# A change to a kernel

A Trainium2 kernel in raw Bass. Each change is traced through the code before it is run; then its result is given, and at the end why.

## The inputs

From the reference program:

~~~python
kernel_name = 'mk_vit_tower_cls_d2_tok_img768_r4_f303fc'
~~~

The reference program's inputs, by name, type and shape:

~~~text
x: float32 [64, 3, 84, 84]
cls_tok: float32 [1, 1, 192]
L0_tok_stem_w: float32 [96, 3, 4, 4]
L0_tok_stem_b: float32 [96]
L0_tok_bn1_g: float32 [96]
L0_tok_bn1_b: float32 [96]
L0_tok_bn1_m: float32 [96]
L0_tok_bn1_v: float32 [96]
L0_tok_off_w: float32 [32, 96, 4, 4]
L0_tok_off_b: float32 [32]
L0_tok_dcn_w: float32 [192, 96, 4, 4]
L0_tok_dcn_b: float32 [192]
L0_tok_bn2_g: float32 [192]
L0_tok_bn2_b: float32 [192]
L0_tok_bn2_m: float32 [192]
L0_tok_bn2_v: float32 [192]
L0_attn_qkv_weight: float32 [576, 192]
L0_attn_proj_weight: float32 [192, 192]
L0_ffn_w1: float32 [768, 192]
L0_ffn_b1: float32 [768]
L0_ffn_alpha_w1: float32 [768]
L0_ffn_alpha_a1: float32 [192]
L0_ffn_w2: float32 [192, 768]
L0_ffn_b2: float32 [192]
L0_ffn_alpha_w2: float32 [192]
L0_ffn_alpha_a2: float32 [768]
L1_attn_qkv_w: float32 [576, 192]
L1_attn_qkv_b: float32 [576]
L1_attn_out_w: float32 [192, 192]
L1_attn_out_b: float32 [192]
L1_attn_rel_pos_emb: float32 [33, 16]
L1_ffn_Ws: float32 [192, 8]
L1_ffn_bs: float32 [8]
L1_ffn_W1: float32 [8, 192, 768]
L1_ffn_b1: float32 [8, 768]
L1_ffn_W2: float32 [8, 768, 192]
L1_ffn_b2: float32 [8, 192]
~~~

## The kernel

This version passes the check below. Parts that the changes do not touch are left out, as marked.

~~~python
import numpy as np
import concourse.bass as bass
from concourse import mybir
from contextlib import ExitStack
F32 = mybir.dt.float32
BF16 = mybir.dt.bfloat16
U32 = mybir.dt.uint32
I32 = mybir.dt.int32
ALU = mybir.AluOpType
ACT = mybir.ActivationFunctionType
AX = mybir.AxisListType
B, CIN, IMG = 64, 3, 84
KP = 4
G1 = IMG // KP
PIX = G1 * G1
G2 = (G1 - KP) // KP + 1
POS = G2 * G2
TOK = POS + 1
TAPS = KP * KP
C1, D = 96, 192
IPT = 4
NT = B // IPT
TT = IPT * TOK
TP = IPT * POS
PK = 111
NK = 4
PIXP = NK * PK
H, DH = 12, 16
KC = 96
FF, FM = 768, 6
E = 8
NREL, MAXREL = 2 * TOK - 1, 16
NS = (B * TOK + E * 127) // 128
R_H, R_P, R_ID, ROW = D, 2 * D, 2 * D + 1, 2 * D + 2
EPS = 1e-5
SLOPE = 0.01
MAGIC = 12582912.0
def view(ap, dims, off=0, whole=False):
    return bass.AP(ap.tensor, ap.offset + off, ([] if whole else [list(ap.ap[0])]) + [list(d) for d in dims])
def build(nc, io, out, debug_stage=None):
    ctx = ExitStack()
    with ctx:
        def sb(name, shape, dt=F32, scope=ctx):
            return scope.enter_context(nc.sbuf_tensor(name, shape, dt))
        def sem(name):
            return ctx.enter_context(nc.semaphore(name))
        psum = ctx.enter_context(nc.psum_tensor("psum", [128, 8, 512], F32))
# ... lines 48 to 118 left out
        eb2 = sb("eb2", [1, E, D])
        mxT = [sb(f"mxT{u}", [KC + 1, 2, TT]) for u in range(2)]
        xgT = [sb(f"xgT{u}", [KC + 1, 2, 128]) for u in range(2)]
        blk = ExitStack()
        a2 = lambda name, shape, dt=F32: [sb(f"{name}{u}", shape, dt, scope=blk) for u in range(2)]
        stat = a2("stat", [TT, 6])
        mv = a2("mv", [TT, 2])
        rstd = a2("rstd", [TT, 1])
        xn = a2("xn", [TT, D])
        xT = a2("xT", [KC + 1, 2, TT])
# ... lines 129 to 220 left out
        out_done = sem("out_done")
        names = ("quant_in kcp_ready ke_ready blk_const cw vz_clear hr_ready exp1_ready wc wt_in moe_in ms_small attn_par quant_pool quant_dve ln_raw ln_stat ln_eps ln_rstd ln_norm xT_tr xT_evac "
                 "qk_ready v_ready v_evac sq_ready hv_ready "
                 "qx_ready kx_ready qT_tr kT_ready qT_evac s_ready se_ready sr_ready smax_ready sc_ready "
# ... lines 225 to 230 left out
        S = {k: sem(k) for k in names}
# ... lines 232 to 235 left out
        TG = IPT + TAPS
# ... lines 237 to 246 left out
        NPAR = len(small) + 1 + IPT
# ... lines 248 to 250 left out
        NW = len(weights)
# ... lines 252 to 254 left out
        NL = len(late) + 2
        NQ = IPT * (TOK * H * NREL)
        scr = nc.dram_tensor("rel_scratch", [NT, NQ], F32).ap()
        xs = nc.dram_tensor("slots_in", [NS * 128, ROW], F32).ap()
        def bcast(name, dst):
            src = io[name]
            if src.shape[0] == 1 and dst.shape[0] > 1:
                n = int(np.prod(src.shape))
                return bass.AP(src.tensor, 0, [[0, dst.shape[0]], [1, n]])
            return src
        def has(t):
            return not isinstance(t, int) or 0 <= t < NT
        def before(t, n):
            return isinstance(t, int) and t < n
        def pipelined(eng, body):
            for t in range(-4, 2):
                body(t, t % 2)
            with eng.Fori(2, NT - 5, 2) as t0:
                for u in range(2):
                    body(t0 + u, u)
            for t in range(NT - 4, NT):
                body(t, t % 2)
        block = ctx.enter_context(nc.Block())
        def load_x(eng, t, u):
            for r in range(2):
                eng.dma_start(xcol[u][64 * r + 1:64 * r + 49, :, :], io["xcol"][bass.ds(t, 1), r, :, :, :]).then_inc(x_in[u], 16)
# ... lines 281 to 304 left out
            sp.wait_ge(stem_ready, IPT * (NT - 3) + IPT)
            load_x(sp, NT - 1, 1)
            for dst, name in weights:
                sp.dma_start(dst[:], bcast(name, dst)).then_inc(S["wt_in"], 16)
            sp.dma_start(xs.rearrange("(j p) d -> j p d", p=128),
                         bass.AP(io["empty"].tensor, 0, [[0, NS], [ROW, 128], [1, ROW]])).then_inc(S["rows_in"], 16)
            sp.wait_ge(h0_ready, NT)
            sp.wait_ge(S["quant_pool"], 8)
            for dst, name in late:
                sp.dma_start(dst[:], bcast(name, dst)).then_inc(S["attn_par"], 16)
            for u in range(2):
                sp.dma_start(ke[u][:, :, TOK:], io["rel_emb"]).then_inc(S["attn_par"], 16)
            for dst, name in ((w1, "e_w1"), (w2, "e_w2"), (eb2, "e_b2")):
                sp.dma_start(dst[:], io[name]).then_inc(S["moe_in"], 16)
            with sp.Fori(0, NT - 1, 2) as t0:
                for u in range(2):
                    t = t0 + u
                    sp.wait_ge(S["se_ready"], t + 1)
                    sp.dma_start(view(scr[bass.ds(t, 1), :], [[H * NREL, TT], [NREL, H], [1, NREL]], whole=True),
                                 view(se[u][:], [[TOK + NREL, H], [1, NREL]], TOK)).then_inc(qr_out[u], 16)
                    sp.wait_ge(qr_out[u], 8 * t0 + 16)
                    for i in range(IPT):
                        sp.dma_start(rel[u][TOK * i:TOK * i + TOK, :, :],
                                     view(scr[bass.ds(t, 1), :], [[H * NREL - 1, TOK], [NREL, H], [1, TOK]],
                                          i * TOK * H * NREL + TOK - 1, whole=True)).then_inc(rel_in[u], 16)
            sp.wait_ge(S["scat_done"], 16 * NT)
            for q in range(4):
                sp.dma_start(xg[q][:], xs[128 * q:128 * q + 128, :]).then_inc(xg_in[q], 16)
            with sp.Fori(0, NS - 7, 4) as j0:
                for q in range(4):
                    sp.wait_ge(S["y_evac"], j0 + q + 3)
                    sp.dma_start(xg[q][:], xs[bass.ds((j0 + q + 4) * 128, 128), :]).then_inc(xg_in[q], 16)
            for q in range(4):
                sp.wait_ge(y_out[q], 16 * (NS // 4))
        @block.gpsimd
        def _(pool):
            g = nc.gpsimd
            g.memset(clsmat[:], 0.0).then_inc(pool_const, 1)
            g.memset(eps[:], EPS).then_inc(pool_const, 1)
            g.memset(mhalf[:], -0.5).then_inc(pool_const, 1)
            g.memset(samp[:, :, :, 0:1], 0.0).then_inc(pool_const, 1)
            for i in range(4):
                g.memset(wmap[i][:, PIX:PIXP], 0.0).then_inc(pool_const, 1)
            pool.wait_ge(S["quant_dve"], 4)
            c = S["quant_pool"]
            for n, (raw, al, q) in enumerate(((raw1, view(alw1[:], [[0, 2], [1, FF]]), wq1),
                                              (raw2, view(alw2[:], [[0, FM], [1, D]]), wq2))):
                g.tensor_tensor(raw[:], raw[:], al, ALU.mult).then_inc(c, 1)
                pool.wait_ge(c, 4 * n + 1)
                g.tensor_scalar(raw[:], raw[:], -8.0, 7.0, ALU.max, ALU.min).then_inc(c, 1)
                pool.wait_ge(c, 4 * n + 2)
                g.tensor_scalar(raw[:], raw[:], MAGIC, None, ALU.add).then_inc(c, 1)
                pool.wait_ge(c, 4 * n + 3)
                g.tensor_scalar(q[:], raw[:], -MAGIC, None, ALU.add).then_inc(c, 1)
            g.memset(ones[:], 1.0).then_inc(S["ms_small"], 1)
            pool.wait_ge(S["ms_small"], 1)
            def ln_root(i, t, u, mvt, rst):
                n = i * NT + t + 1
                pool.wait_ge(S["ln_stat"], n)
                g.tensor_tensor(rst[u][:], mvt[u][:, 1:2], eps[:TT, 0:1], ALU.add).then_inc(S["ln_eps"], 1)
                pool.wait_ge(S["ln_eps"], n)
                g.tensor_tensor(rst[u][:], rst[u][:], mhalf[:TT, 0:1], ALU.pow).then_inc(S["ln_rstd"], 1)
            pool.wait_ge(h0_ready, NT)
            for u in range(2):
                g.memset(xT[u][KC:KC + 1, :, :], 1.0).then_inc(S["ms_small"], 1)
                g.memset(oT[u][KC:KC + 1, :, :], 1.0).then_inc(S["ms_small"], 1)
                g.memset(mxT[u][KC:KC + 1, :, :], 1.0).then_inc(S["ms_small"], 1)
                g.memset(xgT[u][KC:KC + 1, :, :], 1.0).then_inc(S["ms_small"], 1)
            pool.wait_ge(S["ms_small"], 9)
            pool.wait_ge(S["wt_in"], 16 * NW)
            def attention(l):
                with pool.Fori(0, NT - 1, 2) as t0:
                    for u in range(2):
                        ln_root(2 * l, t0 + u, u, mv, rstd)
                    if l == 0:
                        for u in range(2):
                            n = t0 + u + 1
                            pool.wait_ge(S["hv_ready"], n)
                            g.tensor_tensor(hvar[u][:], hvar[u][:], epsdh[:], ALU.add).then_inc(S["hv_eps"], 1)
                            pool.wait_ge(S["hv_eps"], n)
                            g.tensor_tensor(hvar[u][:], hvar[u][:], mhalf[:TT, 0:2 * H], ALU.pow).then_inc(S["hrstd_ready"], 1)
                            pool.wait_ge(S["hrstd_ready"], n)
                            g.tensor_tensor(qmask[u][:], view(hvar[u][:], [[1, 2 * H], [0, IPT]]),
                                            view(maskdh[:], [[0, 2 * H], [1, IPT]]), ALU.mult).then_inc(S["qmask_ready"], 1)
                    for u in range(2):
                        n = l * NT + t0 + u + 1
                        if l == 0:
                            pool.wait_ge(S["qmask_ready"], n)
                        pool.wait_ge(S["cen_ready"], n)
                        m = (bmask if l else qmask[u])
                        g.tensor_tensor(kx[u], view(cen[u][:, H, :], [[DH, H], [0, IPT], [1, DH]]),
                                        view(m[:, H, :], [[IPT, H], [1, IPT], [0, DH]]), ALU.mult).then_inc(S["kx_ready"], 1)
            for u in range(2):
                g.memset(vz[u][:], 0.0).then_inc(S["vz_clear"], 1)
            pool.wait_ge(S["vz_clear"], 2)
            for u in range(2):
                g.memset(view(vz[u][:, 0, 64:], [[4 * 128, 3], [128 + DH, 4], [1, DH]]), 1.0).then_inc(S["vz_clear"], 1)
            def roots0(t, u):
                if has(t + 4):
                    ln_root(0, t + 4, u, mv, rstd)
            pipelined(pool, roots0)
            def ffn_root(t):
                if t < NT:
                    pool.wait_ge(S["f_stat"], t + 1)
                    g.tensor_tensor(frs[:, t, :], fmv[:, t, 1:2], eps[:TT, 0:1], ALU.add).then_inc(S["f_eps"], 1)
                    pool.wait_ge(S["f_eps"], t + 1)
                    g.tensor_tensor(frs[:, t, :], frs[:, t, :], mhalf[:TT, 0:1], ALU.pow).then_inc(S["f_root"], 1)
            def add_bias(t):
                pool.wait_ge(S["f_norm"], t + 1)
                g.tensor_tensor(h[:, t, :], h[:, t, :], fb2[:], ALU.add).then_inc(S["hb_ready"], 1)
            ffn_root(0)
            for t in range(IPT):
                ffn_root(t + 1)
                add_bias(t)
            pool.wait_ge(S["hattn_ready"], NT)
            for u in range(2):
                g.memset(vz[u][:], 0.0).then_inc(S["vz_clear"], 1)
            for c in range(NT // IPT + 1):
                for t in range(IPT * c, IPT * c + IPT):
                    if c > 0:
                        pool.wait_ge(S["f2_scaled"], t - IPT + 1)
                        pool.wait_ge(S["hb_ready"], t - IPT + 1)
                        g.tensor_tensor(h[:, t - IPT, :], h[:, t - IPT, :], f2[t % 2][:], ALU.add).then_inc(S["hffn_ready"], 1)
                    if t + IPT < NT:
                        ffn_root(t + IPT + 1)
                        add_bias(t + IPT)
            pool.wait_ge(S["attn_par"], 16 * NL)
            def spread_keys(t, u):
                pool.wait_ge(S["kcp_ready"], t + 1)
                g.tensor_tensor(kx[u], view(kcp[u][:], [[DH, H], [0, IPT], [1, DH]]),
                                view(bmask[:], [[IPT, H], [1, IPT], [0, DH]]), ALU.mult).then_inc(S["kx_ready"], 1)
            def roots1(t, u):
                if has(t + 4):
                    ln_root(1, t + 4, u, mv, rstd)
                if has(t + 3):
                    spread_keys(t + 3, 1 - u)
            pipelined(pool, roots1)
            pool.wait_ge(S["hattn_ready"], 2 * NT)
            g.tensor_copy(mrow[:, :, R_H:R_H + D], h[:]).then_inc(S["rows_ready"], 1)
            g.tensor_copy(mrow[:, :, R_ID].bitcast(U32), tokid[:]).then_inc(S["rows_ready"], 1)
            pool.wait_ge(S["slot_ready"], 1)
            pool.wait_ge(S["pmax_ready"], 1)
            pool.wait_ge(S["mxn_ready"], NT)
            pool.wait_ge(S["rows_ready"], 2)
            pool.wait_ge(S["rows_in"], 16)
            for t in range(NT):
                g.indirect_dma_start(out=xs, out_offset=bass.IndirectOffsetOnAxis(ap=slot[:, t:t + 1], axis=0),
                                     in_=mrow[:, t, :], in_offset=None).then_inc(S["scat_done"], 16)
            for j in range(NS):
                q = j % 4
                pool.wait_ge(S["y_evac"], j + 3)
                g.indirect_dma_start(out=out.rearrange("b n d -> (b n) d"),
                                     out_offset=bass.IndirectOffsetOnAxis(ap=yrow[q][:], axis=0),
                                     in_=yo[q][:], in_offset=None, bounds_check=B * TOK - 1,
                                     oob_is_err=False).then_inc(y_out[q], 16)
        @block.tensor
        def _(pe):
            mm = nc.tensor.matmul
            def stem(t, u, c, first=False):
                if c == 0:
                    pe.wait_ge(x_in[u], 32 if first else 16 * (t - u) + 32)
                if not (first and c == 0):
                    pe.wait_ge(hpix_ready, IPT * t + 2 * c)
                for k in range(NK):
                    for r in range(2):
                        m = mm(stem_ps[r][:PK, k * C1:(k + 1) * C1], xcol[u][64 * r:64 * r + 49, c, k * PK:(k + 1) * PK],
                               wstem[64 * r:64 * r + 49, :], start=True, stop=True)
                        if k == NK - 1:
                            m.then_inc(stem_ready, 1)
            def turn_stem(t, u, b, first=False):
                pe.wait_ge(hpix_ready, IPT * t + b + 1)
                if not (first and b < 2):
                    pe.wait_ge(tr_evac, TG * t + b - 1)
                for k in range(NK):
                    m = nc.tensor.transpose(bank[b % 2][:C1, k * PK:(k + 1) * PK], hpix[u][:, b, k, :], ident[:PK, :PK])
                m.then_inc(tr_ready, 1)
            def offsets(t):
                pe.wait_ge(tr_evac, TG * t + IPT)
                for k in range(TAPS):
                    at = (k // KP) * G1 + k % KP
                    m = mm(off_ps, woff[:, k, :], view(hch[:, 0, :], [[PIXP, IPT], [KP * G1, G2], [KP, G2]], at),
                           start=(k == 0), stop=(k == TAPS - 1))
                m.then_inc(off_ready, 1)
            def turn_offsets(t):
                pe.wait_ge(off_evac, t + 1)
                mm(offT_ps, offsb[:], ident[:2 * TAPS, :2 * TAPS], start=True, stop=True).then_inc(offT_ready, 1)
            def turn_map(t, k):
                pe.wait_ge(wmap_ready, TAPS * t + k + 1)
                pe.wait_ge(tr_evac, TG * t + IPT + k - 1)
                for j in range(NK):
                    m = nc.tensor.transpose(bank[k % 2][:PK, j * TP:(j + 1) * TP],
                                            wmap[k % 4][:, j * PK:(j + 1) * PK], ident[:TP, :TP])
                m.then_inc(tr_ready, 1)
            def sample(t, u, b, k0, k1):
                if k0 == 0 and not (isinstance(t, int) and t == 0 and b < 2):
                    pe.wait_ge(samp_evac, IPT * t + b - 1)
                for k in range(k0, k1):
                    m = mm(samp_ps[b % 2][:C1, 0:TAPS * POS], hpix[u][:, b, k, :],
                           wmapT[u][:, k, :, b * POS:(b + 1) * POS], start=(k == 0), stop=(k == NK - 1))
                if k1 == NK:
                    m.then_inc(samp_ready, 1)
            def tile(t, u, nxt):
                n, un = t + 1, 1 - u
                if nxt:
                    stem(n, un, 0)
                pe.wait_ge(tr_evac, TG * t + TG)
                sample(t, u, 0, 0, 2)
                if nxt:
                    stem(n, un, 1)
                sample(t, u, 0, 2, 4)
                if nxt:
                    turn_stem(n, un, 0)
                    turn_stem(n, un, 1)
                sample(t, u, 1, 0, 2)
                if nxt:
                    turn_stem(n, un, 2)
                    turn_stem(n, un, 3)
                sample(t, u, 1, 2, 4)
                if nxt:
                    offsets(n)
                sample(t, u, 2, 0, 1)
                if nxt:
                    turn_offsets(n)
                sample(t, u, 2, 1, 4)
                sample(t, u, 3, 0, 3)
                if nxt:
                    turn_map(n, 0)
                sample(t, u, 3, 3, 4)
                if nxt:
                    turn_map(n, 1)
                pe.wait_ge(samp_evac, IPT * t + IPT)
                for k in range(TAPS):
                    mm(dcn_ps, view(samp[:, k, 0, 0:1], [[1, TT]]), wdcn[:, k, :], start=(k == 0), stop=False)
                    if nxt and k < TAPS - 2:
                        turn_map(n, k + 2)
                mm(dcn_ps, notcls[:], shift2[:], start=False, stop=True).then_inc(dcn_ready, 1)
            pe.wait_ge(par_ready, 1)
            pe.wait_ge(ones_ready, 4)
            stem(0, 0, 0, first=True)
            stem(0, 0, 1, first=True)
            pe.wait_ge(par_in, 16 * NPAR)
            pe.wait_ge(pool_const, 8)
            for b in range(IPT):
                turn_stem(0, 0, b, first=True)
            offsets(0)
            turn_offsets(0)
            for k in range(TAPS):
                turn_map(0, k)
            pe.wait_ge(par_ready, 4)
            tile(0, 0, True)
            with pe.Fori(1, NT - 1, 2) as t:
                for u in (1, 0):
                    tile(t + (1 - u), u, True)
            tile(NT - 1, 1, False)
            tr = nc.tensor.transpose
            W = TOK + NREL
            pe.wait_ge(S["wt_in"], 16 * NW)
            pe.wait_ge(S["ms_small"], 9)
            def turn_tokens(l, t, u):
                pe.wait_ge(S["ln_norm"], l * NT + t + 1)
                if l:
                    pe.wait_ge(S["v_evac"], NT + t - 1)
                elif not before(t, 2):
                    pe.wait_ge(S["qT_evac"], t - 1)
                for c in range(2):
                    m = tr(xT_ps[:, c * TT:(c + 1) * TT], xn[u][:, c * KC:(c + 1) * KC], ident[:TT, :TT])
                m.then_inc(S["xT_tr"], 1)
            def queries_keys(l, t, u):
                n = l * NT + t
                pe.wait_ge(S["xT_evac"], n + 1)
                if not (l == 0 and before(t, 1)):
                    pe.wait_ge(S["qx_ready"], n)
                if l and not before(t, 1):
                    pe.wait_ge(S["kcp_ready"], t)
                for c in range(2):
                    m = mm(qk_ps, xT[u][0:KC + c, c, :], wqkv[l][0:KC + c, c, 0:2 * D], start=(c == 0), stop=(c == 1))
                m.then_inc(S["qk_ready"], 1)
            def values(l, t, u):
                for c in range(2):
                    m = mm(v_ps[l], xT[u][0:KC + c, c, :], wqkv[l][0:KC + c, c, 2 * D:3 * D], start=(c == 0), stop=(c == 1))
                m.then_inc(S["v_ready"], 1)
            def turn_qk0(t, u):
                pe.wait_ge(S["qx_ready"], t + 1)
                if has(t + 1):
                    pe.wait_ge(S["xT_evac"], t + 2)
                for c in range(2 * H // 4):
                    dst = bank[0][:, c * TT:(c + 1) * TT] if c < 4 else bank[2][:, (c - 4) * TT + 0:(c - 3) * TT]
                    m = tr(dst, view(qkp[u][:, 4 * c, :], [[1, 128]]), ident[:TT, :TT])
                m.then_inc(S["qT_tr"], 1)
            def scores0(t, u, c):
                if c == 0:
                    pe.wait_ge(S["qT_evac"], t + 1)
                    if not before(t, 1):
                        pe.wait_ge(S["exp_ready"], t)
                    if not before(t, 2):
                        pe.wait_ge(S["hattn_ready"], t - 1)
                    pe.wait_ge(S["v_evac"], t + 1)
                for j in range(4):
                    rows = slice(32 * j, 32 * j + 32)
                    m = mm(bank[4 + j][:TT, c * TT:(c + 1) * TT], qT[u][rows, 3 + c, :], qT[u][rows, c, :], start=True, stop=True)
                if c == 2:
                    m.then_inc(S["s_ready"], 1)
            def weighted0(t, u, c):
                if c == 0:
                    pe.wait_ge(S["exp_ready"], t + 1)
                    pe.wait_ge(S["v_evac"], t + 1)
                    if not before(t, 1):
                        pe.wait_ge(S["o_evac"], t)
                for j in range(4):
                    m = mm(bank[3][:, c * TT:(c + 1) * TT], vz[u][:, 4 * c + j, :], pT0[u][:, 3 * j + c, :],
                           start=(j == 0), stop=(j == 3))
                if c == 2:
                    m.then_inc(S["o_ready"], 1)
            def project0(t, u):
                pe.wait_ge(S["o_evac"], t + 1)
                if has(t + 1):
                    pe.wait_ge(S["exp_ready"], t + 2)
                for c in range(3):
                    m = mm(proj_ps[0], oT0[u][:, c, :], wproj[0][:, c, :], start=(c == 0), stop=(c == 2))
                m.then_inc(S["proj_ready"], 1)
            def tile0(t, u):
                if has(t + 3):
                    turn_tokens(0, t + 3, 1 - u)
                for c in range(3):
                    if has(t):
                        weighted0(t, u, c)
                    if has(t + 1):
                        scores0(t + 1, 1 - u, c)
                if has(t + 2):
                    turn_qk0(t + 2, u)
                if has(t + 3):
                    queries_keys(0, t + 3, 1 - u)
                if has(t + 2):
                    if has(t + 1):
                        pe.wait_ge(S["exp_ready"], t + 2)
                    values(0, t + 2, u)
                if has(t):
                    project0(t, u)
# ... lines 643 to 647 left out
            def turn_quant(t):
                pe.wait_ge(S["fq3"], t + 1)
                if t >= 2:
                    pe.wait_ge(S["xqT_evac"], t - 1)
                for c in range(2):
                    m = tr(bank[t % 2][:KC, :].bitcast(BF16)[:, c * TT:c * TT + TT], xq[t % 2][:, c * KC:c * KC + KC], identb[:TT, :TT])
                m.then_inc(S["xqT_tr"], 1)
            def hidden(n):
                c, k = n // FM, n % FM
                if k == 0:
                    pe.wait_ge(S["xqT_evac"], IPT * c + IPT)
                if n >= 4:
                    pe.wait_ge(S["gel_ready"], n - 3)
                for j in range(2):
                    m = mm(bank[2 + n % 4][:, 0:IPT * TT], wq1[:, j, 128 * k:128 * k + 128], xqT[c % 2][:, j, :], start=(j == 0), stop=(j == 1))
                m.then_inc(S["fh_ready"], 1)
# ... lines 664 to 684 left out
            def turn_qk1(t, u):
                n = NT + t + 1
                pe.wait_ge(S["qx_ready"], n)
                for p in range(H // 2):
                    m = tr(bank[4 + p // 3][:, (p % 3) * TT:(p % 3 + 1) * TT], view(qx[u][:, 2 * p, :, :], [[1, 128]]), ident[:TT, :TT])
                m.then_inc(S["qT_tr"], 1)
                pe.wait_ge(S["kx_ready"], t + 1)
                if not before(t, 1):
                    pe.wait_ge(S["se_ready"], t)
                for p in range(H // 2):
                    m = tr(bank[6 + p // 3][:, (p % 3) * TT:(p % 3 + 1) * TT], view(kx[u][:, 2 * p, :, :], [[1, 128]]), ident[:TT, :TT])
                m.then_inc(S["kT_ready"], 1)
            def scores1(t, u):
                pe.wait_ge(S["qT_evac"], NT + t + 1)
                pe.wait_ge(S["ke_ready"], t + 1)
                for p in range(H // 2):
                    for r in range(2):
                        m = mm(bank[6 + r][:TT, p * W:(p + 1) * W], qT[u][64 * r:64 * r + 64, p, :],
                               ke[u][64 * r:64 * r + 64, p, :], start=True, stop=True)
                m.then_inc(S["s_ready"], 1)
            def turn_probs(t, u, q):
                if q == 0:
                    pe.wait_ge(S["px_ready"], t + 1)
                    pe.wait_ge(S["hattn_ready"], NT + t)
                if q == 2:
                    pe.wait_ge(S["pT_evac"], 3 * t + 1)
                for k in range(4 * q, 4 * q + 4):
                    m = tr(bank[(3, 0, 3)[q]][:TT, (k % 4) * TT:(k % 4 + 1) * TT], px[u][:, k, :], ident[:TT, :TT])
                m.then_inc(S["pT_tr"], 1)
            def weighted1(t, u):
                pe.wait_ge(S["pT_evac"], 3 * t + 3)
                pe.wait_ge(S["v_evac"], NT + t + 1)
                for half in range(2):
                    for i in range(6):
                        hd = 6 * half + i
                        k = 6 * (hd % 2) + hd // 2
                        m = mm(bank[0][:KC, half * TT:(half + 1) * TT], vz[u][:, hd, 0:KC], pT[u][:, k, :],
                               start=(i == 0), stop=(i == 5))
                m.then_inc(S["oT_tr"], 1)
            def project1(t, u):
                pe.wait_ge(S["oT_evac"], t + 1)
                for c in range(2):
                    m = mm(proj_ps[1], oT[u][0:KC + c, c, :], wproj[1][0:KC + c, c, :], start=(c == 0), stop=(c == 1))
                m.then_inc(S["proj_ready"], 1)
            def tile1(t, u):
                if has(t + 2):
                    turn_qk1(t + 2, u)
                if has(t):
                    turn_probs(t, u, 0)
                    turn_probs(t, u, 1)
                if has(t + 3):
                    turn_tokens(1, t + 3, 1 - u)
                if has(t):
                    turn_probs(t, u, 2)
                if has(t + 2):
                    scores1(t + 2, u)
                if has(t + 3):
                    queries_keys(1, t + 3, 1 - u)
                if has(t):
                    weighted1(t, u)
                if has(t + 2):
                    values(1, t + 2, u)
                if has(t):
                    project1(t, u)
            pe.wait_ge(S["attn_par"], 16 * NL)
            pe.wait_ge(S["vz_clear"], 6)
            pipelined(pe, tile1)
            with pe.Fori(0, NT - 1, 2) as t0:
                for u in range(2):
                    pe.wait_ge(S["ln_norm"], 2 * NT + t0 + u + 1)
                    for c in range(2):
                        m = tr(bank[4 * u][:KC, c * TT:c * TT + TT], mx1[u][:, c * KC:c * KC + KC], ident[:TT, :TT])
                    m.then_inc(S["xT_tr"], 1)
                for u in range(2):
                    pe.wait_ge(S["xT_evac"], 2 * NT + t0 + u + 1)
                    for c in range(2):
                        m = mm(bank[1][:TT, bass.ds(E * (t0 + u), E)], mxT[u][0:KC + c, c, :], wr[0:KC + c, c, :], start=(c == 0), stop=(c == 1))
                    m.then_inc(S["lg_ready"], 1)
            pe.wait_ge(S["hot_ready"], 1)
            for c in range(2):
                m = mm(bank[2][:TT, c * NT * E:(c + 1) * NT * E], tri[:, c, :], hot[:], start=True, stop=True)
            m.then_inc(S["rk_ready"], 1)
            pe.wait_ge(S["moe_in"], 48)
            pe.wait_ge(S["owner_ready"], 1)
            def turn_slots(j, q):
                pe.wait_ge(xg_in[q], 4 * (j - q) + 16)
                for c in range(2):
                    m = tr(bank[4 * (q % 2)][:KC, c * 128:c * 128 + 128], xg[q][:, c * KC:c * KC + KC], ident[:])
                m.then_inc(S["xgT_tr"], 1)
            def expert_pair(j, q0, more):
                for u in range(2):
                    pe.wait_ge(S["xgT_evac"], j + u + 1)
                    pe.wait_ge(S["w1_ready"], j + u + 1)
                    for k in range(FM):
                        for c in range(2):
                            m = mm(bank[4 * u + 1 + k // 3][:, (k % 3) * 128:(k % 3 + 1) * 128], w1s[u][0:KC + c, c, k * 128:(k + 1) * 128],
                                   xgT[u][0:KC + c, c, :], start=(c == 0), stop=(c == 1))
                    m.then_inc(S["hid_ready"], 1)
                if more:
                    for u in range(2):
                        turn_slots(j + u + 2, (q0 + 2) % 4 + u)
                ex = [nc.tensor.value_load(owner[0:1, bass.ds(j + u, 1)], min_val=0, max_val=E - 1) for u in range(2)]
                for u in range(2):
                    pe.wait_ge(S["hgel_ready"], j + u + 1)
                    pe.wait_ge(S["y_evac"], j + u + 1)
                    for k in range(FM):
                        mm(bank[4 * u + 3][:, 0:D], hT[u][:, k, :], w2[:, bass.ds(ex[u], 1), k, :], start=(k == 0), stop=False)
                    mm(bank[4 * u + 3][:, 0:D], ones[:], eb2[:, bass.ds(ex[u], 1), :], start=False, stop=True).then_inc(S["y_ready"], 1)
            for q in range(2):
                turn_slots(q, q)
            with pe.Fori(0, NS - 7, 4) as j0:
                for q0 in (0, 2):
                    expert_pair(j0 + q0, q0, True)
            for q0 in (0, 2):
                expert_pair(NS - 4 + q0, q0, q0 == 0)
        @block.scalar
        def _(act):
            def front(t, u, first=False):
                for b in range(IPT):
                    act.wait_ge(stem_ready, IPT * t + b + 1)
                    if not (first and b < 2):
                        act.wait_ge(hpix_ready, IPT * t + b - 1)
                    nc.scalar.activation(leak[b % 2][:], stem_ps[b % 2][:PK, 0:NK * C1], ACT.Copy,
                                         scale=SLOPE).then_inc(leak_ready, 1)
                for b in range(IPT):
                    act.wait_ge(tr_ready, TG * t + b + 1)
                    nc.scalar.activation(hch[:, b, :], bank[b % 2][:C1, 0:PIXP], ACT.Copy).then_inc(tr_evac, 1)
                act.wait_ge(off_ready, t + 1)
                nc.scalar.activation(offsb[:], off_ps, ACT.Copy).then_inc(off_evac, 1)
                act.wait_ge(dist_ready, t + 1)
                nc.scalar.activation(dist[:], dist[:], ACT.Abs).then_inc(abs_ready, 1)
                act.wait_ge(abs_ready, t + 1)
                nc.scalar.activation(tent[:], dist[:], ACT.Relu, bias=1.0, scale=-1.0).then_inc(tent_ready, 1)
            def turn_map(t, u, k):
                act.wait_ge(tr_ready, TG * t + IPT + k + 1)
                nc.scalar.activation(wmapT[u][:, :, k, :],
                                     view(bank[k % 2][:PK, 0:1], [[TP, NK], [1, TP]]), ACT.Copy).then_inc(tr_evac, 1)
            def tile(t, u, nxt):
                if nxt:
                    front(t + 1, 1 - u)
                    for k in range(TAPS):
                        turn_map(t + 1, 1 - u, k)
                act.wait_ge(dcn_ready, t + 1)
                nc.scalar.activation(dleak[:], dcn_ps, ACT.Copy, scale=SLOPE).then_inc(dleak_ready, 1)
# ... lines 829 to 836 left out
            def copy(dst, src):
                return nc.scalar.activation(dst, src, ACT.Copy)
            def tokens_out(l, t, u):
                act.wait_ge(S["xT_tr"], l * NT + t + 1)
                copy(xT[u][0:KC, :, :], xT_ps).then_inc(S["xT_evac"], 1)
            def squares(t, u):
                act.wait_ge(S["qk_ready"], t + 1)
                nc.scalar.activation(view(se[u][:], [[1, 2 * D]]), qk_ps, ACT.Square).then_inc(S["sq_ready"], 1)
            def values_out0(t, u):
                act.wait_ge(S["v_ready"], t + 1)
                copy(view(vz[u][:], [[4 * 128, 3], [128 + DH, 4], [1, DH]]), view(v_ps[0], [[4 * DH, 3], [DH, 4], [1, DH]])).then_inc(S["v_evac"], 1)
            def qk_out0(t, u):
                act.wait_ge(S["qT_tr"], t + 1)
                copy(qT[u][:, 0:4, :], bank[0][:, 0:4 * TT])
                copy(qT[u][:, 4:6, :], bank[2][:, 0:2 * TT]).then_inc(S["qT_evac"], 1)
            def exp0(t, u):
                act.wait_ge(S["s_ready"], t + 1)
                nc.scalar.activation(view(pT0[u][:], [[3 * TT, 4], [1, 3 * TT]]), view(bank[4][:TT, :], [[512, 4], [1, 3 * TT]]), ACT.Exp,
                                     scale=DH ** 0.5).then_inc(S["exp_ready"], 1)
            def tile0(t, u):
                if has(t + 3):
                    tokens_out(0, t + 3, 1 - u)
                if has(t + 1):
                    exp0(t + 1, 1 - u)
                if has(t + 2):
                    qk_out0(t + 2, u)
                if has(t + 3):
                    squares(t + 3, 1 - u)
                if has(t + 2):
                    values_out0(t + 2, u)
# ... lines 867 to 869 left out
            def quant_last(t):
                act.wait_ge(S["fq2"], t + 1)
                if t >= 2:
                    act.wait_ge(S["xqT_tr"], t - 1)
                nc.scalar.activation(xq[t % 2][:], xn[t % 2][:], ACT.Copy, bias=-MAGIC).then_inc(S["fq3"], 1)
            def quant_out(t):
                act.wait_ge(S["xqT_tr"], t + 1)
                i = t % IPT
                copy(xqT[t // IPT % 2][:, :, i * TT:(i + 1) * TT], view(bank[t % 2][:KC, :].bitcast(BF16), [[TT, 2], [1, TT]])).then_inc(S["xqT_evac"], 1)
            def hidden_quant(n):
                act.wait_ge(S["gq_ready"], n + 1)
                nc.scalar.activation(hq[n // FM % 2][:, n % FM, :], gel[n % 3][:], ACT.Copy, bias=-MAGIC).then_inc(S["hq_ready"], 1)
# ... lines 882 to 902 left out
            def keys_out(t, u):
                act.wait_ge(S["qk_ready"], NT + t + 1)
                copy(kcp[u][:], qk_ps[:, D:2 * D]).then_inc(S["kcp_ready"], 1)
            def values_out1(t, u):
                act.wait_ge(S["v_ready"], NT + t + 1)
                for half in range(2):
                    m = copy(view(vz[u][:, 6 * half, :], [[128 + DH, 6], [1, DH]]), view(v_ps[1][:, half * KC:], [[DH, 6], [1, DH]]))
                m.then_inc(S["v_evac"], 1)
            def queries_out(t, u):
                act.wait_ge(S["qT_tr"], NT + t + 1)
                copy(view(qT[u][:], [[3 * TT, 2], [1, 3 * TT]]), view(bank[4], [[512, 2], [1, 3 * TT]])).then_inc(S["qT_evac"], 1)
            def scores_out(t, u):
                act.wait_ge(S["s_ready"], NT + t + 1)
                copy(se[u][:], psum[:TT, 6:8, 0:H // 2 * (TOK + NREL)]).then_inc(S["se_ready"], 1)
            def probs_out(t, u, q):
                act.wait_ge(S["pT_tr"], 3 * t + q + 1)
                copy(pT[u][:, 4 * q:4 * q + 4, :], bank[(3, 0, 3)[q]][:TT, 0:4 * TT]).then_inc(S["pT_evac"], 1)
# ... lines 920 to 943 left out
            with act.Fori(0, NT - 1, 2) as t0:
                for u in range(2):
                    act.wait_ge(S["xT_tr"], 2 * NT + t0 + u + 1)
                    copy(mxT[u][0:KC, :, :], bank[4 * u][:KC, 0:2 * TT]).then_inc(S["xT_evac"], 1)
                for u in range(2):
                    copy(mrow[:, bass.ds(t0 + u, 1), 0:D], mx1[u][:]).then_inc(S["mxn_ready"], 1)
# ... lines 950 to 956 left out
        def _(dve):
            v = nc.vector
            def root(x, y, w, eps_, done, n, each=1):
                def step(ins):
                    nonlocal n
                    ins.then_inc(done, 1)
                    n = n + 1
                    dve.wait_ge(done, n)
# ... lines 965 to 999 left out
            def leaky(t, u, b):
                dve.wait_ge(leak_ready, IPT * t + b + 1)
                v.tensor_tensor(hpix[u][:, b, :, :], stem_ps[b % 2][:PK, 0:NK * C1], leak[b % 2][:],
                                ALU.max).then_inc(hpix_ready, 1)
            def distances(t):
                dve.wait_ge(offT_ready, t + 1)
                v.tensor_tensor(pxy[:], offT_ps, posbase[:], ALU.add).then_inc(pxy_ready, 1)
                dve.wait_ge(pxy_ready, t + 1)
                v.tensor_tensor(dist[:], view(pxy[:], [[1, 2 * TAPS], [0, G1]]),
                                view(iota21[:], [[0, 2 * TAPS], [1, G1]]), ALU.subtract).then_inc(dist_ready, 1)
            def make_map(t, k):
                if k >= 4:
                    dve.wait_ge(tr_ready, TG * t + k + 1)
                v.tensor_tensor(view(wmap[k % 4][:], [[G1, G1], [1, G1]]),
                                view(tent[:, k, :], [[1, G1], [0, G1]]),
                                view(tent[:, TAPS + k, :], [[0, G1], [1, G1]]), ALU.mult).then_inc(wmap_ready, 1)
            def sampled(t, b):
                dve.wait_ge(samp_ready, IPT * t + b + 1)
                v.tensor_copy(samp[:, :, b, 1:TOK],
                              view(samp_ps[b % 2][:C1, 0:1], [[POS, TAPS], [1, POS]])).then_inc(samp_evac, 1)
# ... lines 1020 to 1055 left out
                    v.tensor_scalar(am[:, 1:2], am[:, 1:2], 1.0 / FF, None, ALU.mult).then_inc(q, 1)
                elif part == 1:
                    dve.wait_ge(q, 2)
                    v.tensor_tensor(row2[:], alw2[:TT, :], view(am[:TT, 1:2], [[0, D]]), ALU.mult).then_inc(S["fc_done"], 1)
                    dve.wait_ge(S["fc_done"], 3)
                    v.reciprocal(alw2[:], alw2[:]).then_inc(q, 1)
                else:
                    v.reciprocal(alw1[:], alw1[:]).then_inc(q, 1)
                    v.reciprocal(ram[:], am[:]).then_inc(q, 1)
                    v.tensor_scalar(s1[:], alw1c[:], am[:, 0:1], None, ALU.mult).then_inc(q, 1)
                    v.tensor_copy(identb[:], ident[:]).then_inc(q, 3)
            for b in range(IPT):
                leaky(0, 0, b)
            fold_second(n)
            distances(0)
            dve.wait_ge(tent_ready, 1)
            for k in range(TAPS):
                make_map(0, k)
            tile(0, 0, True, quant_constants)
            with dve.Fori(1, NT - 1, 2) as t:
                for u in (1, 0):
                    tile(t + (1 - u), u, True)
            dve.wait_ge(S["wt_in"], 16 * NW)
            cw = S["cw"]
            wq_ = view(wqkv[0][:], [[3 * D, 2], [DH, 2 * H], [1, DH]])
            v.tensor_reduce(wmean[:], wq_, AX.X, ALU.add).then_inc(cw, 1)
            dve.wait_ge(cw, 1)
            v.tensor_scalar(wmean[:], wmean[:], 1.0 / DH, None, ALU.mult).then_inc(cw, 1)
            dve.wait_ge(cw, 2)
            v.tensor_tensor(wq_, wq_, view(wmean[:], [[2 * H, 2], [1, 2 * H], [0, DH]]), ALU.subtract).then_inc(cw, 1)
            tile(NT - 1, 1, False)
            def norm(t, i, u, mvt, rst, dst):
                dve.wait_ge(S["ln_rstd"], i * NT + t + 1)
                v.tensor_scalar(dst, h[:, bass.ds(t, 1), :], mvt[u][:, 0:1], rst[u][:, 0:1],
                                ALU.subtract, ALU.mult).then_inc(S["ln_norm"], 1)
            def ln(l, t, u):
                dve.wait_ge(S["hffn_ready"] if l else h0_ready, t + 1)
                v.bn_stats(stat[u][:], h[:, bass.ds(t, 1), :]).then_inc(S["ln_raw"], 1)
                dve.wait_ge(S["ln_raw"], l * NT + t + 1)
                v.memset(tick[:], 0.0)
                v.bn_aggr(mv[u][:], stat[u][:]).then_inc(S["ln_stat"], 1)
            def residual(l, t):
                dve.wait_ge(S["proj_ready"], l * NT + t + 1)
                v.tensor_tensor(h[:, bass.ds(t, 1), :], h[:, bass.ds(t, 1), :], proj_ps[l], ALU.add).then_inc(S["hattn_ready"], 1)
            wc = S["wc"]
            for u in range(2):
                v.memset(qkp[u][:, :, DH + IPT:], 0.0).then_inc(wc, 1)
                v.tensor_scalar(view(qkp[u][:, 0, DH:], [[32, H], [1, IPT]]), view(mask[:], [[0, H], [1, IPT]]), -1.0, 64.0,
                                ALU.add, ALU.mult).then_inc(wc, 1)
                v.tensor_copy(view(qkp[u][:, H, DH:], [[32, H], [1, IPT]]), view(mask[:], [[0, H], [1, IPT]])).then_inc(wc, 1)
            dve.wait_ge(wc, 6)
            v.memset(tick[:], 0.0).then_inc(S["blk_const"], 1)
            def head_norm(t, u):
                n = root(hvar[u][:], hroot[u][:], hwork[u][:], DH * EPS, S["hr_ready"], 11 * t)
                v.tensor_tensor(qkp[u][:, :, 0:DH], view(qk_ps, [[DH, 2 * H], [1, DH]]), view(hroot[u][:], [[1, 2 * H], [0, DH]]),
                                ALU.mult).then_inc(S["qx_ready"], 1)
            def head_squares(t, u):
                dve.wait_ge(S["sq_ready"], t + 1)
                v.tensor_reduce(hvar[u][:], view(se[u][:], [[DH, 2 * H], [1, DH]]), AX.X, ALU.add).then_inc(S["hv_ready"], 1)
                dve.wait_ge(S["hv_ready"], t + 1)
            def divide(t, u):
                dve.wait_ge(S["o_ready"], t + 1)
                v.reciprocal(rden[:], bank[3][64:128, 0:3 * TT]).then_inc(S["rr_ready"], 1)
                dve.wait_ge(S["rr_ready"], t + 1)
                v.tensor_tensor(oT0[u][:], bank[3][:64, 0:3 * TT], rden[:], ALU.mult).then_inc(S["o_evac"], 1)
            def tile0(t, u):
                if has(t):
                    divide(t, u)
                if has(t + 4):
                    ln(0, t + 4, u)
                    norm(t + 4, 0, u, mv, rstd, xn[u][:])
                if has(t + 3):
                    head_squares(t + 3, 1 - u)
                if has(t):
                    residual(0, t)
                if has(t + 3):
                    head_norm(t + 3, 1 - u)
            pipelined(dve, tile0)
            b, br = bound, S["bound_ready"]
            v.tensor_scalar(b[:, 0:1], ram[:, 1:2], -10.0, None, ALU.mult).then_inc(br, 1)
            dve.wait_ge(br, 1)
            v.scalar_tensor_tensor(b[:, 0:1], ram[:, 1:2], 10.0, b[:, 0:1], ALU.mult, ALU.max).then_inc(br, 1)
            dve.wait_ge(br, 2)
            v.tensor_scalar(b[:, 1:2], b[:, 0:1], -1.0, -8.0, ALU.mult, ALU.max).then_inc(br, 1)
            v.tensor_scalar(b[:, 2:3], b[:, 0:1], 7.0, None, ALU.min).then_inc(br, 1)
            dve.wait_ge(br, 4)
            def stats(t):
                if t < NT:
                    dve.wait_ge(S["hattn_ready"], t + 1)
                    v.bn_stats(stat[t % 2][:], h[:, t, :]).then_inc(S["f_raw"], 1)
                    dve.wait_ge(S["f_raw"], t + 1)
                    v.bn_aggr(fmv[:, t, :], stat[t % 2][:]).then_inc(S["f_stat"], 1)
            def quant_first(t):
                x = xn[t % 2][:]
                if t >= 2:
                    dve.wait_ge(S["fq3"], t - 1)
                dve.wait_ge(S["f_root"], t + 1)
                v.tensor_scalar(x, h[:, t, :], fmv[:, t, 0:1], frs[:, t, :], ALU.subtract, ALU.mult).then_inc(S["f_norm"], 1)
                dve.wait_ge(S["f_norm"], t + 1)
                v.tensor_scalar(x, x, ram[:TT, 0:1], -8.0, ALU.mult, ALU.max).then_inc(S["fq1"], 1)
                dve.wait_ge(S["fq1"], t + 1)
                v.tensor_scalar(x, x, 7.0, MAGIC, ALU.min, ALU.add).then_inc(S["fq2"], 1)
            def scale_out(t):
                dve.wait_ge(S["f2_ready"], t + 1)
                if t >= 2:
                    dve.wait_ge(S["hffn_ready"], t - 1)
                v.tensor_tensor(f2[t % 2][:], bank[6 + t % 2][:TT, 0:D], row2[:], ALU.mult).then_inc(S["f2_scaled"], 1)
            def clip(n):
                gk = gel[n % 3]
                dve.wait_ge(S["gel_ready"], n + 1)
                v.tensor_scalar(gk[:], gk[:], ram[:, 1:2], b[:, 1:2], ALU.mult, ALU.max).then_inc(S["gc_ready"], 1)
                dve.wait_ge(S["gc_ready"], n + 1)
                v.tensor_scalar(gk[:], gk[:], b[:, 2:3], MAGIC, ALU.min, ALU.add).then_inc(S["gq_ready"], 1)
            stats(0)
            stats(1)
            for t in range(IPT):
                stats(t + 2)
                quant_first(t)
            for c in range(NT // IPT):
                for k in range(FM):
                    clip(FM * c + k)
                    if k < IPT and c > 0:
                        scale_out(IPT * (c - 1) + k)
                    if k < IPT and c + 1 < NT // IPT:
                        stats(IPT * (c + 1) + k + 2)
                        quant_first(IPT * (c + 1) + k)
            for i in range(IPT):
                scale_out(NT - IPT + i)
            dve.wait_ge(S["attn_par"], 16 * NL)
            def spread_queries(t, u):
                dve.wait_ge(S["kcp_ready"], t + 1)
                v.tensor_tensor(qx[u], view(qk_ps, [[DH, H], [0, IPT], [1, DH]]),
                                view(bmask[:], [[IPT, H], [1, IPT], [0, DH]]), ALU.mult).then_inc(S["qx_ready"], 1)
            def keys(t, u):
                dve.wait_ge(S["kT_ready"], t + 1)
                for half in range(2):
                    m = v.tensor_reduce(ke[u][:, 3 * half:3 * half + 3, 0:TOK],
                                        view(bank[6 + half], [[TT, 3], [1, TOK], [TOK, IPT]]), AX.X, ALU.add)
                m.then_inc(S["ke_ready"], 1)
            def shifted(t, u):
                dve.wait_ge(S["se_ready"], t + 1)
                dve.wait_ge(rel_in[u], 32 * (t - u) + 64)
                v.tensor_tensor(sc[u][:], view(se[u][:], [[TOK + NREL, H], [1, TOK]]), rel[u][:], ALU.add).then_inc(S["sr_ready"], 1)
                dve.wait_ge(S["sr_ready"], t + 1)
                v.tensor_reduce(smax[u][:], sc[u][:], AX.X, ALU.max).then_inc(S["smax_ready"], 1)
                dve.wait_ge(S["smax_ready"], t + 1)
                v.tensor_tensor(sc[u][:], sc[u][:], view(smax[u][:], [[1, H], [0, TOK]]), ALU.subtract).then_inc(S["sc_ready"], 1)
            def probabilities(t, u):
                dve.wait_ge(S["exp1_ready"], t + 1)
                v.tensor_reduce(rsum[u][:], prob[u][:], AX.X, ALU.add).then_inc(S["rs_ready"], 1)
                dve.wait_ge(S["rs_ready"], t + 1)
                v.reciprocal(rsum[u][:], rsum[u][:]).then_inc(S["rr_ready"], 1)
                dve.wait_ge(S["rr_ready"], NT + t + 1)
                v.tensor_tensor(pmask[u][:], view(rsum[u][:], [[1, H], [0, IPT]]), view(mask[:], [[0, H], [1, IPT]]),
                                ALU.mult).then_inc(S["pmask_ready"], 1)
                dve.wait_ge(S["pmask_ready"], t + 1)
                v.tensor_tensor(view(px[u][:], [[TT, H], [TOK, IPT], [1, TOK]]), view(prob[u][:], [[TOK, H], [0, IPT], [1, TOK]]),
                                view(pmask[u][:], [[IPT, H], [1, IPT], [0, TOK]]), ALU.mult).then_inc(S["px_ready"], 1)
            def tile1(t, u):
# ... lines 1215 to 1218 left out
                if has(t + 4):
                    ln(1, t + 4, u)
                if has(t + 3):
                    spread_queries(t + 3, 1 - u)
# ... lines 1223 to 1226 left out
                if has(t + 4):
                    norm(t + 4, 1, u, mv, rstd, xn[u][:])
                if has(t):
                    dve.wait_ge(S["hattn_ready"], NT + t + 1)
# ... lines 1231 to 1240 left out
            def router_norm(t, u):
                v.tensor_scalar(mx1[u][:], h[:, bass.ds(t, 1), :], mmv[:, bass.ds(t, 1), 0:1], mrs[:, bass.ds(t, 1), :],
                                ALU.subtract, ALU.mult).then_inc(S["ln_norm"], 1)
# ... lines 1244 to 1302 left out
            def expert_weights(j, u, first=False):
                ex = nc.vector.value_load(owner[0:1, bass.ds(j, 1)], min_val=0, max_val=E - 1)
                if not first:
                    dve.wait_ge(S["hid_ready"], j - 1)
                v.tensor_copy(w1s[u][:], w1[:, bass.ds(ex, 1), :, :]).then_inc(S["w1_ready"], 1)
            dve.wait_ge(S["owner_ready"], 1)
            dve.wait_ge(S["moe_in"], 48)
            def slots_out(j, u):
                dve.wait_ge(S["xgT_tr"], j + 1)
                v.tensor_copy(xgT[u][0:KC, :, :], bank[4 * u][:KC, 0:256]).then_inc(S["xgT_evac"], 1)
            def results(j0):
                for q0 in (0, 2):
                    for u in range(2):
                        expert_weights(j0 + q0 + u + 2, u)
                    for u in range(2):
                        if not (isinstance(j0, int) and j0 + q0 + u + 2 >= NS):
                            slots_out(j0 + q0 + u + 2, u)
                    for u in range(2):
                        q = q0 + u
                        dve.wait_ge(S["y_ready"], j0 + q + 1)
                        if not (isinstance(j0, int) and j0 == 0):
                            dve.wait_ge(y_out[q], 4 * j0)
                        v.tensor_copy(yrow[q][:], xg[q][:, R_ID:R_ID + 1].bitcast(U32))
# ... lines 1326 to 1335 left out
def kernel(**a):
# ... lines 1337 to 1361 left out
    def rows(w, b=None):
        wt = w.T.reshape(2, KC, -1).transpose(1, 0, 2)
        last = np.zeros((1, 2, w.shape[0]), f)
        if b is not None:
            last[0, 1] = b
        return np.concatenate([wt, last], 0)
# ... lines 1368 to 1377 left out
    arr["rel_emb"] = np.broadcast_to(np.tile(emb.T, (2 * IPT, 1))[:, None, :], (128, H // 2, NREL))
# ... lines 1379 to 1402 left out
    for k, v in arr.items():
        v = np.ascontiguousarray(v)
        feed[f"in_{k}"] = v
        io[k] = nc.dram_tensor(f"in_{k}", v.shape, mb.dt.from_np(v.dtype), kind="ExternalInput").ap()
    out = nc.dram_tensor("out_0", (B, TOK, D), F32, kind="ExternalOutput").ap()
# ... lines 1408 to 1411 left out
~~~

## The check

Each version is built for the chip and then run in the instruction-level simulator with its race detector on. The run must end, and the outputs must be finite and agree with the reference within bounds. A version can fail by a data race, a semaphore race, a deadlock, NaN or inf, wrong values, a read of memory that it has not written, or a refusal by the build. The simulator fills memory that was never written with NaN and refuses most reads of bytes that still belong to an earlier tile.

## Change 1, to the kernel above

~~~diff
--- before.py
+++ after.py
@@ -368,9 +368,7 @@
             for u in range(2):
                 g.memset(xT[u][KC:KC + 1, :, :], 1.0).then_inc(S["ms_small"], 1)
                 g.memset(oT[u][KC:KC + 1, :, :], 1.0).then_inc(S["ms_small"], 1)
-                g.memset(mxT[u][KC:KC + 1, :, :], 1.0).then_inc(S["ms_small"], 1)
-                g.memset(xgT[u][KC:KC + 1, :, :], 1.0).then_inc(S["ms_small"], 1)
-            pool.wait_ge(S["ms_small"], 9)
+            pool.wait_ge(S["ms_small"], 5)
             pool.wait_ge(S["wt_in"], 16 * NW)
             def attention(l):
                 with pool.Fori(0, NT - 1, 2) as t0:
@@ -394,13 +392,20 @@
                         m = (bmask if l else qmask[u])
                         g.tensor_tensor(kx[u], view(cen[u][:, H, :], [[DH, H], [0, IPT], [1, DH]]),
                                         view(m[:, H, :], [[IPT, H], [1, IPT], [0, DH]]), ALU.mult).then_inc(S["kx_ready"], 1)
+            for t in range(2):
+                ln_root(0, t, t, mv, rstd)
+            pool.wait_ge(S["ln_rstd"], 2)
+            for u in range(2):
+                g.memset(mxT[u][KC:KC + 1, :, :], 1.0).then_inc(S["ms_small"], 1)
+                g.memset(xgT[u][KC:KC + 1, :, :], 1.0).then_inc(S["ms_small"], 1)
+            pool.wait_ge(S["ms_small"], 9)
             for u in range(2):
                 g.memset(vz[u][:], 0.0).then_inc(S["vz_clear"], 1)
             pool.wait_ge(S["vz_clear"], 2)
             for u in range(2):
                 g.memset(view(vz[u][:, 0, 64:], [[4 * 128, 3], [128 + DH, 4], [1, DH]]), 1.0).then_inc(S["vz_clear"], 1)
             def roots0(t, u):
-                if has(t + 4):
+                if has(t + 4) and not before(t + 4, 2):
                     ln_root(0, t + 4, u, mv, rstd)
             pipelined(pool, roots0)
             def ffn_root(t):
@@ -559,7 +564,7 @@
             tr = nc.tensor.transpose
             W = TOK + NREL
             pe.wait_ge(S["wt_in"], 16 * NW)
-            pe.wait_ge(S["ms_small"], 9)
+            pe.wait_ge(S["ms_small"], 5)
             def turn_tokens(l, t, u):
                 pe.wait_ge(S["ln_norm"], l * NT + t + 1)
                 if l:
@@ -749,6 +754,7 @@
             pe.wait_ge(S["attn_par"], 16 * NL)
             pe.wait_ge(S["vz_clear"], 6)
             pipelined(pe, tile1)
+            pe.wait_ge(S["ms_small"], 9)
             with pe.Fori(0, NT - 1, 2) as t0:
                 for u in range(2):
                     pe.wait_ge(S["ln_norm"], 2 * NT + t0 + u + 1)
@@ -1119,10 +1125,11 @@
                 dve.wait_ge(S["rr_ready"], t + 1)
                 v.tensor_tensor(oT0[u][:], bank[3][:64, 0:3 * TT], rden[:], ALU.mult).then_inc(S["o_evac"], 1)
             def tile0(t, u):
+                if has(t + 4):
+                    ln(0, t + 4, u)
                 if has(t):
                     divide(t, u)
                 if has(t + 4):
-                    ln(0, t + 4, u)
                     norm(t + 4, 0, u, mv, rstd, xn[u][:])
                 if has(t + 3):
                     head_squares(t + 3, 1 - u)
~~~

### Trace

1. Hunks in order.
 - Pool early fills: the `mxT` and `xgT` ones-row memsets leave; the `ms_small` wait drops from 9 to 5.
 - Pool before the `vz` clears: `ln_root` for tiles 0 and 1, `wait_ge(S["ln_rstd"], 2)`, the four moved memsets, a wait for 9. `roots0` skips tiles 0 and 1.
 - PE: the first `ms_small` wait becomes 5; a wait for 9 is added after `pipelined(pe, tile1)`.
 - DVE `tile0`: `ln(0, t + 4, u)` moves ahead of `divide(t, u)`, touching `stat[u]`, `mv[u]`, `tick`, `ln_raw`, `ln_stat`.

2. Can different increments meet `ms_small` 5? `ones` gives 1. The loop runs two trips of `xT` and `oT`, giving 5. Pool waits for 5 before it issues the other four, so 5 means exactly `ones`, both `xT` rows and both `oT` rows. The total is still 1 + 4 + 4 = 9, and 9 needs all of them. Both thresholds are unambiguous.

3. Who reads the moved rows? `mxT[u][0:KC + c, c, :]` is read in the router loop, after PE's new wait for 9. `xgT[u][0:KC + c, c, :]` is read in `expert_pair`, later on PE. ACT and DVE write only rows `0:KC` there, so row 96 has one writer. `xT` is read from `queries_keys` and `oT` from `project1`, both behind 5. No read of an unfilled row appears.

4. Are the `ln_root` calls counted once each? The new calls use t=0,u=0 and t=1,u=1, with n=1 and n=2. In `pipelined`, t=-4 and -3 give tiles 0 and 1, for which `before(t + 4, 2)` is true, so they are skipped. At t=-2 tile 2 uses u=0 and n=3. In the Fori a symbolic t makes `before` false, so t0=2 handles tiles 6 and 7. NT is 16; t=11 handles tile 15 with n=16, and t=12 fails `has`. The sequence 1..16 is complete and the slots match DVE's `u`.

5. Does Pool's early wait form a cycle? DVE at t=-4 runs `ln(0,0,0)`, giving `ln_stat` 1; `norm` waits `ln_rstd` 1, which Pool supplies. At t=-3 DVE runs `ln(0,1,1)` first, giving 2, and `norm` waits `ln_rstd` 2. Only then does `head_squares(0, 0)` wait on ACT's `sq_ready`. So `ln_stat` 2 depends on `h0_ready`, DVE and Pool's first root alone. Pool passes `ln_rstd` 2, fills, and reaches `vz`. Even if PE or ACT held at its loop head for `vz_clear` 4, these two `ln` calls would not need it. DVE's printed path to `pipelined(dve, tile0)` has no `ms_small` or `vz_clear` wait.

6. Does the earlier normalization expose `vz`? `values_out0(0, 0)` writes `vz[0]` after `v_ready` 1. PE reaches that at t=-2, after `turn_tokens(0, 1, 1)` and hence `ln_norm` 2. Before the change, tile 0's root stood behind the `vz` memsets on Pool; now both roots stand ahead, so that incidental chain no longer orders ACT's write. The direct order must come from a `vz_clear` wait. PE's loop head for `tile0` and ACT's loop head are left out, and those lines could hold it. Layer 1 prints an explicit `pe.wait_ge(S["vz_clear"], 6)` before its pipeline, and Pool increments the semaphore to 4 for layer 0. The question stays open; the printed lines show no failure, but neither do they show the closing wait.

7. Does hoisting `ln` overwrite live data? At t=0 it fills `mv[0]` for tile 4. The old value, tile 2, was used by Pool's root before `ln_rstd` 3 and by DVE `norm` at t=-2. At a middle t=6, tile 10 replaces tile 8, normalized at t=4. `rstd[u]` is rewritten by Pool only after `ln_stat` for the new tile, behind that earlier `norm` and many completed DVE waits. `divide` touches `bank[3]`, `rden` and `oT0`; `ln` touches none of them. `residual` writes h tile t, not t+4. At t=12 `ln` is skipped. No conflict.

8. Does `bn_aggr` still see fresh statistics? `ln` moves whole: `wait_ge(S["ln_raw"], l * NT + t + 1)` stays between `bn_stats` and `bn_aggr`. The Trainium skill says such a same-engine read-after-write needs a semaphore, and it is kept. `norm` still waits on `ln_rstd`.

9. New Pool neighbours: the roots read `eps` and `mhalf`, filled by Pool far earlier, and write `rstd` after `h0_ready`. All operands are SBUF, and no PSUM is touched. The second `pow` reads `rstd` only after `ln_eps`.

10. Forecast: counts, slots and dependencies close. The riskiest access is ACT's first `vz` write, whose guard lies in left-out lines; a race there is the main alternative. The riskiest printed access, PE's `mxT` read, is closed by `pe.wait_ge(S["ms_small"], 9)`. A pass is expected.

Verdict before the run: it passes the check (chance of passing: 77 in 100).

### Result

The version passed the check.

## Why change 1 passed

A near version failed with a data race:

~~~text
RaceCondition: Serialization hazard (Pool instruction with Q7 core 6 writing SBUF partitions 96-111 then Pool instruction with Q7 core 0 writing SBUF partitions 96-111): the earlier instruction is Pool instruction #30 and engine Pool is only synchronized with Pool instructions through #29 when the current instruction issues; two Q7 cores both reading, or both writing, the same 16 SBUF partitions at the same time can corrupt data and hang the Pool engine (seen on trn2 hardware). Make the Pool engine wait for the earlier instruction's completion before it issues the current one.
Earlier instruction:
[cut]
~~~

From that version to this one:

~~~diff
--- before.py
+++ after.py
@@ -395,4 +395,5 @@
             for t in range(2):
                 ln_root(0, t, t, mv, rstd)
+            pool.wait_ge(S["ln_rstd"], 2)
             for u in range(2):
                 g.memset(mxT[u][KC:KC + 1, :, :], 1.0).then_inc(S["ms_small"], 1)
~~~

The tightest place is on Pool, between the second added `ln_root` and the moved fills.

`POS` is 25, `TOK` 26 and `TT` 104, so the `pow` writing `rst[u][:]` covers partitions 0-103 and core 6 handles 96-103. `g.memset(mxT[u][KC:KC + 1, :, :], 1.0)` starts at partition 96, so core 0 handles that row. Without a wait, cores 6 and 0 can both write within partitions 96-111, though the buffers differ. `pool.wait_ge(S["ln_rstd"], 2)` holds the fill until both `pow` instructions have finished.

The near version lacks only that line, and its message names core 6, then core 0, on 96-111. The printed part cuts the operands, but #30 is likely tile 1's `pow`: the wait on `ln_eps` at 2 already covers the add before it, which fits "through #29". The later instruction is likely the first `mxT` fill.

The rule for two cores writing the same 16 partitions comes from the message. The Trainium skill's GPSIMD engine page supplies the premise that consecutive Pool instructions are no barrier between cores. On the other side, `pool.wait_ge(S["ms_small"], 9)` separates the partition-96 fills from the `vz` clears that start at 0.

On a chip. No chip run of this version is shown, and a pass in the simulator leaves that open.

The trace in hindsight. The forecast was right. Steps 2 to 5 soundly closed the counts and the cycle question, but no step closed the hazard the near run shows: step 5 treats the `ln_rstd` wait only as a possible cycle, and step 9 checks the new Pool neighbours without mapping cores to partitions.

Step 10 is false: "The riskiest printed access, PE's `mxT` read". It is Pool's first `mxT` fill after the second `pow`, closed by `pool.wait_ge(S["ln_rstd"], 2)`.

Step 6 rested on left-out loop heads; the pass settles its `vz` doubt for this check, without showing which line orders the write. Recounting with `NT` 16 confirms tiles 0 to 15 once each and `ms_small` at 5 and 9.

To carry over. When a change puts Pool instructions with different start partitions next to each other, map each Q7 core from its operand's start partition, and where two different cores write the same 16 partitions, find the wait on the earlier instruction's completion, even if the buffers differ.
